# A change to a kernel

A Trainium2 kernel in raw Bass. Each change is traced through the code before it is run; then its result is given, and at the end why.

## The kernel

This version passes the check below. Parts that the changes do not touch are left out, as marked.

~~~python
from contextlib import ExitStack
import numpy as np
import concourse.bass as bass
from concourse import mybir
F32 = mybir.dt.float32
BF16 = mybir.dt.bfloat16
ALU = mybir.AluOpType
ACT = mybir.ActivationFunctionType
AX_X = mybir.AxisListType.X
P = 128
Q_PARTS = (0, 0, 1, 0, 2, 1)
K_PARTS = (0, 1, 0, 2, 0, 1)
# ... lines 13 to 17 left out
B_IDENT, B_DENOM, B_SCORE, B_MAX1, B_EXP1, B_PICK = 0, 128, 256, 384, 512, 640
# ... lines 19 to 36 left out
        for part in range(3):
# ... lines 38 to 42 left out
    def wait_ge(self, sem, value):
        name = sem.name
        if value > self.passed.get(name, 0):
            self.e.wait_ge(sem, value)
            self.passed[name] = value
def semaphores(nc, ctx, stage, names):
    return {n: ctx.enter_context(nc.semaphore(f"{stage}_{n}")) for n in names.split()}
class Net:
    def __init__(self, nc, ctx, B, L, D):
        self.nc, self.B, self.L, self.D = nc, B, L, D
        self.T = L // P
        sb = lambda n, s, d=F32: ctx.enter_context(nc.sbuf_tensor(n, s, d))
        self.x = sb("x", [P, B * self.T, D])
        self.cf = sb("const_f_sb", [P, F_COLS])
        self.cb = sb("const_b_sb", [P, B_COLS], BF16)
# ... lines 58 to 64 left out
        self.ident = self.cf[:, F_IDENT:F_IDENT + P]
        self.ones = self.cf[:, F_ONES:F_ONES + P]
        self.ident_b = self.cb[:, B_IDENT:B_IDENT + P]
    def xb(self, b):
        return self.x[:, b * self.T:(b + 1) * self.T, :]
    def mask(self, at):
# ... lines 71 to 86 left out
H, HD = 16, 16
HALF = 8
GROUP = 4
STACK = 6 * HD
TWO_ONES = float(np.array([0x3F803F80], np.uint32).view(np.float32)[0])
# ... lines 92 to 94 left out
    for pair in range(2):
# ... lines 96 to 101 left out
UNITS = units_of_group()
N_UNITS = len(UNITS)
PAIR_UNITS = N_UNITS // 2
HALF_UNITS = 2 * N_UNITS
WHERE = {(h, ib): (u, off) for u, segs in enumerate(UNITS) for h, ib, off in segs}
ATTEND = ((3,), (2,), (1, 0))
BACK_LAG = 10
TURN_SLOT = 3
S_BUFS, INV_BUFS, PROB_BUFS = 11, 3, 13
M_BUFS = 5
STATS_AT, XN_AT, TURN_AT, SPLIT_AT, GATHER_AT, VALUES_AT, SUFFIX_AT = 0, (1, 2), (2, 3), 4, 14, (15, 16), (17, 18)
GROUP_AT, ROW_AT = (9, 13), 14
def width(segs):
    return max(off + (ib + 1) * P for _, ib, off in segs)
def m_col(h, ib):
    return (h % 2) * 4 + ib
def attended_by(n):
# ... lines 119 to 127 stand in the diff
                     ks[0:rows, s, hh, 0:w], start=(k == 0), stop=mask is None, skip_group_check=True)
        if mask is not None:
# ... lines 130 to 136 stand in the diff
            for h in range(GROUP):
# ... lines 138 to 144 stand in the diff
    order = []
    for n in range(total + HALF_UNITS):
        half, at = divmod(n, HALF_UNITS)
        if n % PAIR_UNITS == TURN_SLOT and 0 < n // PAIR_UNITS <= total // PAIR_UNITS:
            order.append(("maxima", n // PAIR_UNITS - 1))
        for k in range(2):
            if at == GROUP_AT[k] and half:
                order.append(("group", 2 * half - 2 + k))
        if half and half % 2 == 0 and ROW_AT <= at < ROW_AT + 4:
            order.append((("turned", "projected")[(at - ROW_AT) % 2], half // 2 - 1, (at - ROW_AT) // 2))
    return {use: i + 1 for i, use in enumerate(order)}
class AttentionWeights:
    def __init__(self, net, ctx, kind, args):
        self.net, self.kind, self.args = net, kind, args
        sb = lambda n, s: ctx.enter_context(net.nc.sbuf_tensor(f"{kind}_{n}", s, F32))
        D = net.D
# ... lines 161 to 166 left out
        self.sem = ctx.enter_context(net.nc.semaphore(f"{kind}_weights_loaded"))
# ... lines 168 to 192 left out
    net.x_loaded = [ctx.enter_context(nc.semaphore(f"x{b}_loaded")) for b in range(net.B)]
# ... lines 194 to 217 left out
def ratio_prep(b, what):
    order = ["x0", "x1"] + [f"{k}{m}" for m in range(2) for k in ("q", "nq", "k", "nk", "va", "vb")]
    return len(order) * b + order.index(what) + 1
def ratio_attention(net, w):
    nc, B, L, D, T = net.nc, net.B, net.L, net.D, net.T
    halves, total = 2 * B, 2 * B * HALF_UNITS
    post = post_uses(total)
    with ExitStack() as ctx:
        s = semaphores(nc, ctx, "ratio", RATIO_SEMS)
        sb = lambda n, sh, d=F32: ctx.enter_context(nc.sbuf_tensor(f"ratio_{n}", sh, d))
        qs = sb("q_stack", [P, 2, HALF, L], BF16)
        ks = sb("k_stack", [P, 2, HALF, L], BF16)
# ... lines 230 to 233 left out
        values_ones = sb("v_ones", [P, 2, T, HALF, 32])
        prob = sb("prob", [P, PROB_BUFS, L])
        o_group = sb("o_group", [P, 2, L])
        o_tok = sb("o_tok", [P, T, D])
        oT = sb("o_T", [P, 2, L // 2])
        rec = sb("rec_den", [P, T, GROUP])
        mx = sb("max_cols", [P, M_BUFS, 8])
        neg = sb("neg_max", [P, M_BUFS, 8])
        m_rest = sb("m_rest", [P, 2, 8])
        m_parts = sb("m_parts", [P, M_BUFS, 3, 8], BF16)
        mT = sb("m_T", [24, M_BUFS, P], BF16)
# ... lines 245 to 252 left out
        den_bank, dot_banks, exp_banks, o_bank, prep_bank, post_bank = bk[0], bk[1:3], bk[3:5], bk[5], bk[6], bk[7]
        sides = "qk"
        gathered = lambda half: (s[f"gathered{half % 2}"], 16 * 14 * (half // 2 + 1))
        def pe(q):
            e = q.e
            def turn_x(b, pair):
                use = ratio_prep(b, f"x{pair}")
# ... lines 260 to 276 left out
            def values(half, pair):
                b, m = divmod(half, 2)
                q.wait_ge(s["prep_read"], ratio_prep(b, f"v{'ab'[pair]}{m}") - 1)
                for tt in range(2):
                    t = 2 * pair + tt
                    for c in range(2):
                        i = e.matmul(prep_bank[:, tt * P:(tt + 1) * P], xnT[:, c, t * P:(t + 1) * P],
                                     w.w_in[:, c, 2 * D + m * P:2 * D + (m + 1) * P], start=(c == 0), stop=(c == 1))
                i.then_inc(s["prep_filled"])
# ... lines 286 to 289 left out
            def dots(n):
# ... lines 291 to 293 left out
            def shift(n):
# ... lines 295 to 318 left out
            def turn_group(g):
                q.wait_ge(s["o_group"], g + 1)
                q.wait_ge(s["post_read"], post["group", g] - 1)
                for t in range(T):
                    i = e.transpose(post_bank[:, t * P:(t + 1) * P], o_group[:, g % 2, t * P:(t + 1) * P], net.ident)
                i.then_inc(s["post_filled"])
# ... lines 325 to 379 left out
            def exponential(n):
                wd = width(UNITS[n % N_UNITS])
                q.wait_ge(s["shifted"], n + 1)
                if n >= PROB_BUFS:
                    q.wait_ge(s["attended"], attended_by(n - PROB_BUFS))
                e.activation(prob[:, n % PROB_BUFS, 0:wd], exp_banks[n % 2][:, 0:wd], ACT.Exp).then_inc(s["prob"])
# ... lines 386 to 409 left out
            def keep_row(b, pair):
                q.wait_ge(s["post_filled"], post["turned", b, pair])
                e.activation(oT[:, :, :], post_bank[:, :].rearrange("p (c t) -> p c t", c=2), ACT.Copy).then_inc(s["post_read"])
# ... lines 413 to 435 left out
        def dve(q):
# ... lines 437 to 465 left out
            def values(half, pair):
                b, m = divmod(half, 2)
                by_head = lambda a: a.rearrange("p (h d) -> p h d", h=HALF)
                q.wait_ge(w.sem, w.loaded)
                q.wait_ge(s["v_ones"], 1)
                q.wait_ge(s["prep_filled"], ratio_prep(b, f"v{'ab'[pair]}{m}"))
                q.wait_ge(s["attended"], 3 * (2 * half - 2))
                for tt in range(2):
                    i = e.tensor_tensor(values_ones[:, half % 2, 2 * pair + tt, :, 0:HD], by_head(prep_bank[:, tt * P:(tt + 1) * P]),
                                        by_head(w.bias_v[:, m * P:(m + 1) * P]), ALU.add)
                i.then_inc(s["prep_read"])
# ... lines 477 to 496 left out
                    e.tensor_scalar(neg[:, ms, :], mx[:, ms, :], -1.0, None, ALU.mult).then_inc(s["m_neg"])
# ... lines 498 to 501 left out
                    e.tensor_copy(part(0), neg[:, ms, :]).then_inc(s["m_hi"])
                if step == 2:
                    q.wait_ge(s["m_hi"], pair + 1)
                    e.tensor_tensor(m_rest[:, 0, :], neg[:, ms, :], part(0), ALU.subtract).then_inc(s["m_rest0"])
                if step == 3:
                    q.wait_ge(s["m_rest0"], pair + 1)
                    e.tensor_copy(part(1), m_rest[:, 0, :]).then_inc(s["m_mid"])
                if step == 4:
                    q.wait_ge(s["m_mid"], pair + 1)
                    e.tensor_tensor(m_rest[:, 1, :], m_rest[:, 0, :], part(1), ALU.subtract).then_inc(s["m_rest1"])
                if step == 5:
                    q.wait_ge(s["m_rest1"], pair + 1)
                    e.tensor_copy(part(2), m_rest[:, 1, :]).then_inc(s["m_lo"])
# ... lines 515 to 517 left out
                e.tensor_copy(mT[:, pair % M_BUFS, :], post_bank[0:24, 0:P // 2].bitcast(BF16)).then_inc(s["post_read"])
# ... lines 519 to 522 left out
                e.tensor_copy(o_group[:, g % 2, :], o_bank[:, :]).then_inc(s["o_group"])
            def finish_group(g):
# ... lines 525 to 536 left out
            def add_row(b, pair):
                xs = net.x[:, b * T + 2 * pair:b * T + 2 * pair + 2, :]
                q.wait_ge(s["post_filled"], post["projected", b, pair])
                q.wait_ge(s["x_bias"], b + 1)
                e.tensor_tensor(xs, post_bank[:, :].rearrange("p (t d) -> p t d", t=2), xs, ALU.add).then_inc(s["post_read"])
# ... lines 542 to 557 left out
            for n in range(total + HALF_UNITS):
                half, at = divmod(n, HALF_UNITS)
                pair, i = divmod(n, PAIR_UNITS)
                splits = 0 < pair <= total // PAIR_UNITS and i < 2
# ... lines 562 to 583 left out
                g, part = divmod(n - BACK_LAG - N_UNITS, N_UNITS)
# ... lines 585 to 614 left out
        def sp(q):
# ... lines 616 to 629 left out
            def gather(half):
                st, sem = half % 2, gathered(half)[0]
# ... lines 632 to 657 left out
        with nc.Block() as block:
# ... lines 659 to 667 left out
            @block.gpsimd
            def _(e):
                pool(Seq(e))
# ... lines 671 to 709 stand in the diff
                     for c in "qk"]
# ... lines 711 to 717 stand in the diff
            def turn_x(b, pair):
                q.wait_ge(s["xn"], 2 * b + pair + 1)
                q.wait_ge(s["prep_read"], zeroed_prep(b, f"x{pair}") - 1)
                turn_blocks(e, prep_bank, lambda t: xn[:, t % 2, :], pair, net.ident).then_inc(s["prep_filled"])
            def project(half, side):
                b, m = divmod(half, 2)
                q.wait_ge(w.sem, w.loaded)
                q.wait_ge(s["prep_read"], zeroed_prep(b, f"{sides[side]}{m}") - 1)
                e.matmul(prep_bank[:, :], w.w_in[:, side, :], xnT[:, m, :], start=True, stop=True).then_inc(s["prep_filled"])
            def values(half, pair):
                b, m = divmod(half, 2)
                q.wait_ge(s["prep_read"], zeroed_prep(b, f"v{'ab'[pair]}{m}") - 1)
                for tt in range(2):
                    t = 2 * pair + tt
                    i = e.matmul(prep_bank[:, tt * P:(tt + 1) * P], xnT[:, m, t * P:(t + 1) * P], w.w_in[:, 2, :],
                                 start=True, stop=True)
                i.then_inc(s["prep_filled"])
            def suffix_sums(b, pair):
                q.wait_ge(s["v_flat"], 4 * b + 4)
                q.wait_ge(s["prep_read"], zeroed_prep(b, f"s{pair}") - 1)
                for tt in range(2):
                    ib = 2 * pair + tt
                    for jb in range(ib, T):
                        upper = net.cf[:, F_TRI:F_TRI + P] if jb == ib else net.ones
                        i = e.matmul(prep_bank[:, tt * 256:(tt + 1) * 256], upper, v_flat[:, jb, :],
                                     start=(jb == ib), stop=(jb == T - 1))
                i.then_inc(s["prep_filled"])
# ... lines 745 to 779 stand in the diff
                q.wait_ge(s["post_read"], post["turned", b, pair] - 1)
                turn_blocks(e, post_bank, lambda t: o_tok[:, t, :], pair, net.ident).then_inc(s["post_filled"])
            def project_row(b, pair):
                q.wait_ge(s["post_read"], post["projected", b, pair] - 1)
                for tt in range(2):
                    for c in range(2):
                        i = e.matmul(post_bank[:, tt * D:(tt + 1) * D], oT[:, c, tt * P:(tt + 1) * P],
                                     w.w_o[:, c, :], start=(c == 0), stop=(c == 1))
                i.then_inc(s["post_filled"])
            def prepare(half, at):
                b, m = divmod(half, 2)
                if m == 0 and at in TURN_AT:
                    turn_x(b, TURN_AT.index(at))
                if SPLIT_AT <= at < SPLIT_AT + 2:
                    project(half, at - SPLIT_AT)
                if at in VALUES_AT:
                    values(half, VALUES_AT.index(at))
                if m == 1 and at in SUFFIX_AT:
# ... lines 798 to 804 stand in the diff
                if half + 1 < halves:
# ... lines 806 to 824 stand in the diff
                cols = slice(b * T, (b + 1) * T)
                q.wait_ge(s["bn_aggr"], b + 1)
                e.activation(net.rstd[:, cols], net.mean_var[:, cols, 1], ACT.Ln, bias=net.eps_ln[:, :]).then_inc(s["log_var"])
                q.wait_ge(s["log_var"], b + 1)
                e.activation(net.rstd[:, cols], net.rstd[:, cols], ACT.Exp, scale=-0.5).then_inc(s["rstd"])
            def keep_x(b, pair):
                q.wait_ge(s["prep_filled"], zeroed_prep(b, f"x{pair}"))
                e.activation(xnT[:, :, pair * 256:(pair + 1) * 256],
                             prep_bank[:, :].rearrange("p (c t) -> p c t", c=2), ACT.Copy).then_inc(s["prep_read"])
            def split(half, side):
                b, m = divmod(half, 2)
                q.wait_ge(w.sem, w.loaded)
                q.wait_ge(s["prep_filled"], zeroed_prep(b, f"{sides[side]}{m}"))
                q.wait_ge(s[f"parts_{sides[side]}"], 16 * half)
                e.activation(parts[:, side, 0, :], prep_bank[:, :], ACT.Identity, bias=w.bias_qk[:, side:side + 1]).then_inc(s["hi"])
            def keep_suffix(b, pair):
                q.wait_ge(s["prep_filled"], zeroed_prep(b, f"s{pair}"))
                q.wait_ge(s["masked_part"], 4 * (b - 1))
# ... lines 843 to 863 stand in the diff
            def prepare(half, at):
                b, m = divmod(half, 2)
                if m == 0 and at == STATS_AT:
                    root(b)
                if m == 0 and at in TURN_AT:
                    keep_x(b, TURN_AT.index(at))
                if SPLIT_AT <= at < SPLIT_AT + 2:
                    split(half, at - SPLIT_AT)
                if m == 1 and at in SUFFIX_AT:
                    keep_suffix(b, SUFFIX_AT.index(at))
# ... lines 874 to 890 stand in the diff
            e = q.e
            def normal(b, pair):
                q.wait_ge(s["rstd"], b + 1)
                q.wait_ge(s["bn_aggr"], b + 1)
                q.wait_ge(s["prep_filled"], zeroed_prep(b, "x0") if pair else zeroed_prep(b - 1, "x1") if b else 0)
                for tt in range(2):
                    t = b * T + 2 * pair + tt
                    i = e.tensor_scalar(xn[:, tt, :], net.x[:, t, :], net.mean_var[:, t, 0:1],
                                        net.rstd[:, t:t + 1], ALU.subtract, ALU.mult)
# ... lines 900 to 909 left out
            def values(half, pair):
                b, m = divmod(half, 2)
                q.wait_ge(w.sem, w.loaded)
                q.wait_ge(s["v_ones"], 1)
                q.wait_ge(s["prep_filled"], zeroed_prep(b, f"v{'ab'[pair]}{m}"))
                q.wait_ge(s["attended"], 3 * (2 * half - 2))
                q.wait_ge(s["v_flat"], 2 * (half - 2) + pair + 1)
                for tt in range(2):
                    i = e.tensor_tensor(values_ones[:, half % 2, 2 * pair + tt, :, 0:HD], by_head(prep_bank[:, tt * P:(tt + 1) * P]),
                                        by_head(w.bias_v[:, m * P:(m + 1) * P]), ALU.add)
                i.then_inc(s["prep_read"])
# ... lines 921 to 959 stand in the diff
                out = o_tok[:, :, gb * 64:(gb + 1) * 64].rearrange("p t (h d) -> p t h d", h=GROUP)
                sums, cnt = num[:, g % 2, :, :, :], c_cnt[:, g % 2, :, :]
                q.wait_ge(s["post_filled"], post["group", g])
                q.wait_ge(s["masked_part"], g + 1)
                q.wait_ge(s["o_tok"], g)
                e.tensor_tensor(rec[:, :, :], view[:, :, :, HD], cnt, ALU.add).then_inc(s["den_sum"])
                e.tensor_tensor(sums, view[:, :, :, 0:HD], sums, ALU.add).then_inc(s["post_read"])
                q.wait_ge(s["den_sum"], g + 1)
                e.reciprocal(rec[:, :, :], rec[:, :, :]).then_inc(s["rec_den"])
                q.wait_ge(s["rec_den"], g + 1)
                q.wait_ge(s["post_read"], post["group", g])
                if b:
                    q.wait_ge(s["post_filled"], post["turned", b - 1, 1])
                e.tensor_tensor(out, sums, rec[:, :, :].unsqueeze(3).to_broadcast([P, T, GROUP, HD]), ALU.mult).then_inc(s["o_tok"])
            def add_row(b, pair):
                xs = net.x[:, b * T + 2 * pair:b * T + 2 * pair + 2, :]
                q.wait_ge(s["post_filled"], post["projected", b, pair])
                q.wait_ge(s["x_bias"], b + 1)
                e.tensor_tensor(xs, post_bank[:, :].rearrange("p (t d) -> p t d", t=2), xs, ALU.add).then_inc(s["post_read"])
            def prepare(half, at):
                b, m = divmod(half, 2)
                if m == 0 and at == STATS_AT:
                    net.row_stats(q, b, net.stats_in, s["bn_stats"], s["bn_aggr"])
                if m == 0 and at in XN_AT:
                    normal(b, XN_AT.index(at))
                if SPLIT_AT <= at < SPLIT_AT + 2:
# ... lines 986 to 1014 stand in the diff
            e = q.e
            def split(half, side):
                q.wait_ge(s["mid"], 2 * half + side + 1)
                e.tensor_tensor(parts[:, side, 2, :], rest[:, :], parts[:, side, 1, :], ALU.subtract).then_inc(s["lo"])
            def flat_values(half, pair):
                b, m = divmod(half, 2)
                q.wait_ge(s["prep_read"], zeroed_prep(b, f"v{'ab'[pair]}{m}"))
                q.wait_ge(s["prep_filled"], zeroed_prep(b - 1, "s1") if b else 0)
                for tt in range(2):
                    t = 2 * pair + tt
                    i = e.tensor_copy(by_head(v_flat[:, t, m * P:(m + 1) * P]), values_ones[:, half % 2, t, :, 0:HD])
                i.then_inc(s["v_flat"])
            def masked_part(g):
                b, gb = divmod(g, 4)
                q.wait_ge(s["c_masked"], 2 * g + 2)
# ... lines 1030 to 1061 stand in the diff
            e = q.e
            def send_parts(half, side):
                q.wait_ge(s["lo"], 2 * half + side + 1)
                q.wait_ge(s["hi"], 2 * half + side + 1)
                if half >= 2:
                    q.wait_ge(*gathered(half - 2))
# ... lines 1068 to 1094 stand in the diff
                sp(Seq(e))
            @block.scalar
            def _(e):
# ... lines 1098 to 1116 left out
        self.net, self.args = net, args
        sb = lambda n, s: ctx.enter_context(net.nc.sbuf_tensor(f"ternary_{n}", s, F32))
        self.up = sb("w_up_T", [P, 2, F])
        self.down = sb("w_down_T", [P, FC, net.D])
def lowrank_feed_forward(net, args, ternary, zeroed):
    nc, B, L, D, T = net.nc, net.B, net.L, net.D, net.T
    n_slots = B * FC
    PREP_AT = {"xa": 1, "xb": 2, "rank": 3}
    W_FIRST, TURNS = 17, 16
# ... lines 1126 to 1130 left out
    order = [(0, "xa"), (0, "xb"), (0, "rank")]
    for n in range(n_slots):
        b, f = divmod(n, FC)
        for what, at in PREP_AT.items():
# ... lines 1135 to 1141 left out
    prep = {use: i + 1 for i, use in enumerate(order)}
    post = lambda b, pair: 2 * b + pair + 1
    with ExitStack() as ctx:
        sb = lambda n, s, d=F32: ctx.enter_context(nc.sbuf_tensor(n, s, d))
# ... lines 1146 to 1148 left out
        scale = sb("lowrank_x_scale", [P, B * T])
# ... lines 1150 to 1166 left out
        h_banks, prep_bank, post_bank, down_banks = bk[0:2], bk[2], bk[3], bk[4:8]
# ... lines 1168 to 1305 left out
                e.tensor_tensor(xs, post_bank[:, :].rearrange("p (t d) -> p t d", t=2), xs, ALU.add).then_inc(s["post_read"])
# ... lines 1307 to 1326 left out
                e.tensor_tensor(net.xb(b), net.xb(b), b2[:, :].unsqueeze(1).to_broadcast([P, T, D]), ALU.add).then_inc(s["x_bias"])
# ... lines 1328 to 1383 left out
    nc, B, L, D, T = net.nc, net.B, net.L, net.D, net.T
    n_slots = B * FC
    with ExitStack() as ctx:
        sb = lambda n, s, d=F32: ctx.enter_context(nc.sbuf_tensor(f"ternary_{n}", s, d))
        s = semaphores(nc, ctx, "ternary", """std scale rms xn turned xnT up gelu h_squared h_summed down h_rows h_rms
            h_rms_eps h_scale x_added stored""")
        scale = sb("x_scale", [P, B * T])
# ... lines 1391 to 1395 left out
        total = sb("square_sum", [P, 2, L])
        hs = sb("h_scale", [P, 2, T])
        bk = net.banks
        h_banks, prep_bank, post_bank, down_banks = bk[0:2], bk[2], bk[3], bk[4:8]
# ... lines 1400 to 1507 left out
            e.tensor_tensor(scale[:, :], scale[:, :], rms[:, :], ALU.mult).then_inc(s["scale"])
# ... lines 1509 to 1555 left out
def two_layer_kernel(nc, a, out):
    B, L, D = a["L0_attn_x"].shape
    with ExitStack() as ctx:
        net = Net(nc, ctx, B, L, D)
# ... lines 1560 to 1589 left out
~~~

## The check

Each version is built for the chip and then run in the instruction-level simulator with its race detector on. The run must end, and the outputs must be finite and agree with the reference within bounds. A version can fail by a data race, a semaphore race, a deadlock, NaN or inf, wrong values, a read of memory that it has not written, or a refusal by the build. The simulator fills memory that was never written with NaN and refuses most reads of bytes that still belong to an earlier tile.

## Change 1, to the kernel above

~~~diff
--- before.py
+++ after.py
@@ -119,9 +119,9 @@
     g, u = divmod(n, N_UNITS)
     part = max(k for k, blocks in enumerate(ATTEND) for _, ib, _ in UNITS[u] if ib in blocks)
     return 3 * g + part + 1
-def product(e, net, n, bank, qs, ks, rows, mask):
+def product(e, net, n, bank, qs, ks, rows, mask, stacks=2):
     g, u = divmod(n, N_UNITS)
-    s = (g // 2) % 2
+    s = (g // 2) % stacks
     for k, (h, ib, off) in enumerate(UNITS[u]):
         w, hh = (ib + 1) * P, (g % 2) * GROUP + h
         i = e.matmul(bank[:, off:off + w], qs[0:rows, s, hh, ib * P:(ib + 1) * P],
@@ -130,7 +130,7 @@
             i = e.matmul(bank[:, off + w - P:off + w], net.ident_b, net.mask(mask),
                          start=False, stop=True, skip_group_check=True)
     return i
-def attend(e, g, part, o_bank, values_ones, prob):
+def attend(e, g, part, o_bank, values_ones, prob, bufs=PROB_BUFS):
     vs, base = (g // 2) % 2, g * N_UNITS
     for ib in ATTEND[part]:
         for jb in range(ib + 1):
@@ -138,7 +138,7 @@
                 u, off = WHERE[h, ib]
                 i = e.matmul(o_bank[32 * h:32 * h + 32, ib * P:(ib + 1) * P],
                              values_ones[:, vs, jb, (g % 2) * GROUP + h, :],
-                             prob[:, (base + u) % PROB_BUFS, off + jb * P:off + (jb + 1) * P],
+                             prob[:, (base + u) % bufs, off + jb * P:off + (jb + 1) * P],
                              start=(jb == 0), stop=(jb == ib), skip_group_check=True)
     return i
 def post_uses(total):
@@ -671,39 +671,62 @@
             @block.tensor
             def _(e):
                 pe(Seq(e))
+ZEROED_LAG = 16
+FOLD_PROBS = 11
+STACKS, FOLDS, TURNED = 3, 8, 3
+FOLD_ROWS = 3
+F_GATHER_AT = 10
+GROUPS_FROM, ROWS_FROM = ZEROED_LAG + N_UNITS + 5, ZEROED_LAG + 4 * N_UNITS + 7
+def group_at(n, groups):
+    g, at = divmod(n - GROUPS_FROM, N_UNITS)
+    return g if at == 0 and 0 <= g < groups else None
+def row_at(n, rows):
+    b, at = divmod(n - ROWS_FROM, 2 * HALF_UNITS)
+    return (b, at) if at < 4 and 0 <= b < rows else (None, None)
+def fold_uses(total):
+    order = []
+    for n in range(total + 3 * HALF_UNITS):
+        if n % PAIR_UNITS == TURN_SLOT and 0 < n // PAIR_UNITS <= total // PAIR_UNITS:
+            order.append(("maxima", n // PAIR_UNITS - 1))
+        if group_at(n, total // N_UNITS) is not None:
+            order.append(("group", group_at(n, total // N_UNITS)))
+        b, at = row_at(n, total // HALF_UNITS // 2)
+        if b is not None:
+            order.append((("turned", "projected")[at % 2], b, at // 2))
+    return {use: i + 1 for i, use in enumerate(order)}
 ZEROED_SEMS = """bn_stats bn_aggr out_stats out_aggr log_var rstd xn prep_filled prep_read hi mid lo
-    parts_q parts_k gathered0 gathered1 v_ones v_flat dots maxima m_neg c_masked m_hi m_rest0 m_mid m_rest1 m_lo
-    post_filled post_read shifted prob attended o_group masked_part den_sum rec_den o_tok x_bias"""
+    parts_q parts_k gathered0 gathered1 gathered2 v_ones v_flat k_ones dots maxima m_zero m_neg c_masked m_hi m_rest m_mid m_lo
+    m_folded0 m_folded1 m_folded2 m_folded3 post_filled post_read shifted prob attended o_group masked_part den_sum rec_den o_tok x_bias"""
 def zeroed_prep(b, what):
     order = ["x0", "x1"] + [f"{k}{m}" for m in range(2) for k in ("q", "k", "va", "vb")] + ["s0", "s1"]
     return len(order) * b + order.index(what) + 1
 def zeroed_attention(net, w):
     nc, B, L, D, T = net.nc, net.B, net.L, net.D, net.T
     halves, total = 2 * B, 2 * B * HALF_UNITS
-    post = post_uses(total)
+    post = fold_uses(total)
     with ExitStack() as ctx:
         s = semaphores(nc, ctx, "zeroed", ZEROED_SEMS)
         sb = lambda n, sh, d=F32: ctx.enter_context(nc.sbuf_tensor(f"zeroed_{n}", sh, d))
-        qs = sb("q_stack", [P, 2, HALF, L], BF16)
-        ks = sb("k_stack", [P, 2, HALF, L], BF16)
+        qs = sb("q_stack", [P, STACKS, HALF, L], BF16)
+        ks = sb("k_stack", [P, STACKS, HALF, L], BF16)
         xnT = sb("xn_T", [P, 2, L])
         xn = sb("xn", [P, 2, D])
         parts = sb("parts", [P, 2, 3, L], BF16)
         rest = sb("rest", [P, L])
         values_ones = sb("v_ones", [P, 2, T, HALF, 32])
-        prob = sb("prob", [P, PROB_BUFS, L])
-        o_group = sb("o_group", [P, 2, L])
+        prob = sb("prob", [P, FOLD_PROBS, L])
+        o_group = sb("o_group", [P, L])
         o_tok = sb("o_tok", [P, T, D])
         oT = sb("o_T", [P, 2, L // 2])
         rec = sb("rec_den", [P, T, GROUP])
-        mx = sb("max_cols", [P, M_BUFS, 8])
-        neg = sb("neg_max", [P, M_BUFS, 8])
-        m_rest = sb("m_rest", [P, 2, 8])
-        m_parts = sb("m_parts", [P, M_BUFS, 3, 8], BF16)
-        mT = sb("m_T", [24, M_BUFS, P], BF16)
+        mx = sb("max_cols", [P, FOLDS, 8])
+        neg = sb("neg_max", [P, FOLDS, 8])
+        m_rest = sb("m_rest", [P, 8])
+        m_parts = sb("m_parts", [P, TURNED, P], BF16)
+        mT = sb("m_T", [8 * FOLD_ROWS, TURNED, P], BF16)
         v_flat = sb("v_flat", [P, T, D])
         suffix = sb("v_suffix", [P, 2, T, D])
-        c_masked = sb("c_masked", [P, M_BUFS, 8])
+        c_masked = sb("c_masked", [P, FOLDS, 8])
         num = sb("numer", [P, 2, T, GROUP, HD])
         c_cnt = sb("c_count", [P, 2, T, GROUP])
         part_dram = [[nc.dram_tensor(f"zeroed_parts_{c}{i}", [3, P, L], BF16, kind="Internal").ap() for i in range(2)]
@@ -711,7 +734,8 @@
         bk = net.banks
         dot_banks, exp_banks, o_bank, prep_bank, post_bank = bk[0:3], bk[3:5], bk[5], bk[6], bk[7]
         sides = "qk"
-        gathered = lambda half: (s[f"gathered{half % 2}"], 16 * 12 * (half // 2 + 1))
+        gathered = lambda half: (s[f"gathered{half % STACKS}"], 16 * 12 * (half // STACKS + 1))
+        folded = lambda pair: (s[f"m_folded{pair % 4}"], 16 * FOLD_ROWS * (pair // 4 + 1))
         by_head = lambda a: a.rearrange("p (h d) -> p h d", h=HALF)
         def pe(q):
             e = q.e
@@ -745,35 +769,31 @@
             def dots(n):
                 q.wait_ge(*gathered(n // HALF_UNITS))
                 q.wait_ge(s["maxima"], n - 2)
-                product(e, net, n, dot_banks[n % 3], qs, ks, STACK, B_MAX1).then_inc(s["dots"])
+                product(e, net, n, dot_banks[n % 3], qs, ks, STACK, B_MAX1, STACKS).then_inc(s["dots"])
             def shift(n):
                 g, u = divmod(n, N_UNITS)
-                pair, bank, st = n // PAIR_UNITS, exp_banks[n % 2], (g // 2) % 2
-                q.wait_ge(s["post_read"], post["maxima", pair])
+                pair, bank, st = n // PAIR_UNITS, exp_banks[n % 2], (g // 2) % STACKS
+                q.wait_ge(*folded(pair))
                 q.wait_ge(s["prob"], n - 1)
                 first = True
                 for h, ib, off in UNITS[u]:
-                    wd, hh, c = (ib + 1) * P, (g % 2) * GROUP + h, m_col(h, ib)
+                    wd, hh = (ib + 1) * P, (g % 2) * GROUP + h
                     for jb in range(ib + 1):
-                        e.matmul(bank[:, off + jb * P:off + (jb + 1) * P], ks[0:STACK, st, hh, jb * P:(jb + 1) * P],
-                                 qs[0:STACK, st, hh, ib * P:(ib + 1) * P], start=first, stop=False, skip_group_check=True)
+                        e.matmul(bank[:, off + jb * P:off + (jb + 1) * P], ks[0:STACK + FOLD_ROWS, st, hh, jb * P:(jb + 1) * P],
+                                 qs[0:STACK + FOLD_ROWS, st, hh, ib * P:(ib + 1) * P], start=first, stop=False, skip_group_check=True)
                         first = False
-                    e.matmul(bank[:, off:off + wd], net.cb[0:24, B_PICK + c * P:B_PICK + (c + 1) * P],
-                             mT[:, pair % M_BUFS, :].unsqueeze(1).to_broadcast([24, ib + 1, P]),
-                             start=False, stop=False, skip_group_check=True)
                     i = e.matmul(bank[:, off + wd - P:off + wd], net.ident_b, net.mask(B_EXP1),
                                  start=False, stop=True, skip_group_check=True)
                 i.then_inc(s["shifted"])
             def turn_maxima(pair):
                 q.wait_ge(s["m_lo"], pair + 1)
                 q.wait_ge(s["post_read"], post["maxima", pair] - 1)
-                e.transpose(post_bank[0:24, 0:P // 2].bitcast(BF16),
-                            m_parts[:, pair % M_BUFS, :, :].rearrange("p r c -> p (r c)"), net.ident_b).then_inc(s["post_filled"])
+                e.transpose(post_bank[:, 0:P // 2].bitcast(BF16), m_parts[:, pair % TURNED, :], net.ident_b).then_inc(s["post_filled"])
             def turn_group(g):
                 q.wait_ge(s["o_group"], g + 1)
                 q.wait_ge(s["post_read"], post["group", g] - 1)
                 for t in range(T):
-                    i = e.transpose(post_bank[:, t * P:(t + 1) * P], o_group[:, g % 2, t * P:(t + 1) * P], net.ident)
+                    i = e.transpose(post_bank[:, t * P:(t + 1) * P], o_group[:, t * P:(t + 1) * P], net.ident)
                 i.then_inc(s["post_filled"])
             def turn_row(b, pair):
                 q.wait_ge(s["o_tok"], 4 * b + 4)
@@ -798,7 +818,7 @@
                     suffix_sums(b, SUFFIX_AT.index(at))
             for at in range(HALF_UNITS):
                 prepare(0, at)
-            for n in range(total + HALF_UNITS):
+            for n in range(total + 3 * HALF_UNITS):
                 half, at = divmod(n, HALF_UNITS)
                 if n < total:
                     dots(n)
@@ -806,19 +826,20 @@
                     prepare(half + 1, at)
                 if n % PAIR_UNITS == TURN_SLOT and 0 < n // PAIR_UNITS <= total // PAIR_UNITS:
                     turn_maxima(n // PAIR_UNITS - 1)
-                if half and at in GROUP_AT:
-                    turn_group(2 * half - 2 + GROUP_AT.index(at))
-                if half and half % 2 == 0 and ROW_AT <= at < ROW_AT + 4:
-                    pair, projected = divmod(at - ROW_AT, 2)
-                    (project_row if projected else turn_row)(half // 2 - 1, pair)
-                if 0 <= n - BACK_LAG < total:
-                    shift(n - BACK_LAG)
-                g, part = divmod(n - BACK_LAG - N_UNITS, N_UNITS)
+                g = group_at(n, total // N_UNITS)
+                if g is not None:
+                    turn_group(g)
+                b, step = row_at(n, B)
+                if b is not None:
+                    (project_row if step % 2 else turn_row)(b, step // 2)
+                if 0 <= n - ZEROED_LAG < total:
+                    shift(n - ZEROED_LAG)
+                g, part = divmod(n - ZEROED_LAG - N_UNITS, N_UNITS)
                 if 0 <= g < total // N_UNITS and part < len(ATTEND):
                     q.wait_ge(s["prob"], (g + 1) * N_UNITS)
                     q.wait_ge(s["prep_read"], zeroed_prep(g // 4, f"vb{g // 2 % 2}"))
                     q.wait_ge(s["o_group"], g)
-                    attend(e, g, part, o_bank, values_ones, prob).then_inc(s["attended"])
+                    attend(e, g, part, o_bank, values_ones, prob, FOLD_PROBS).then_inc(s["attended"])
         def act(q):
             e = q.e
             def root(b):
@@ -843,21 +864,21 @@
                 e.activation(suffix[:, b % 2, 2 * pair:2 * pair + 2, :], prep_bank[:, :].rearrange("p (t d) -> p t d", t=2),
                              ACT.Copy).then_inc(s["prep_read"])
             def masked_weight(pair):
-                ms = pair % M_BUFS
+                ms = pair % FOLDS
                 q.wait_ge(s["m_neg"], pair + 1)
-                q.wait_ge(s["masked_part"], (pair - M_BUFS) // 2 + 1)
+                q.wait_ge(s["masked_part"], (pair - FOLDS) // 2 + 1)
                 e.activation(c_masked[:, ms, :], neg[:, ms, :], ACT.Exp, scale=0.25).then_inc(s["c_masked"])
             def exponential(n):
                 wd = width(UNITS[n % N_UNITS])
                 q.wait_ge(s["shifted"], n + 1)
-                if n >= PROB_BUFS:
-                    q.wait_ge(s["attended"], attended_by(n - PROB_BUFS))
-                e.activation(prob[:, n % PROB_BUFS, 0:wd], exp_banks[n % 2][:, 0:wd], ACT.Exp, scale=0.25).then_inc(s["prob"])
+                if n >= FOLD_PROBS:
+                    q.wait_ge(s["attended"], attended_by(n - FOLD_PROBS))
+                e.activation(prob[:, n % FOLD_PROBS, 0:wd], exp_banks[n % 2][:, 0:wd], ACT.Exp, scale=0.25).then_inc(s["prob"])
             def keep_group(g):
                 q.wait_ge(s["attended"], 3 * g + 3)
-                if g >= 2:
-                    q.wait_ge(s["post_filled"], post["group", g - 2])
-                e.activation(o_group[:, g % 2, :], o_bank[:, :], ACT.Copy).then_inc(s["o_group"])
+                if g:
+                    q.wait_ge(s["post_filled"], post["group", g - 1])
+                e.activation(o_group[:, :], o_bank[:, :], ACT.Copy).then_inc(s["o_group"])
             def keep_row(b, pair):
                 q.wait_ge(s["post_filled"], post["turned", b, pair])
                 e.activation(oT[:, :, :], post_bank[:, :].rearrange("p (c t) -> p c t", c=2), ACT.Copy).then_inc(s["post_read"])
@@ -874,17 +895,18 @@
             e.preload_act_table_set("natural_log_exp_and_others")
             for at in range(HALF_UNITS):
                 prepare(0, at)
-            for n in range(total + HALF_UNITS):
+            for n in range(total + 3 * HALF_UNITS):
                 half, at = divmod(n, HALF_UNITS)
-                if n % PAIR_UNITS == 0 and 0 < n <= total:
+                if n % PAIR_UNITS == 2 and 0 < n // PAIR_UNITS <= total // PAIR_UNITS:
                     masked_weight(n // PAIR_UNITS - 1)
                 if half + 1 < halves:
                     prepare(half + 1, at)
-                if half and half % 2 == 0 and at in (ROW_AT, ROW_AT + 2):
-                    keep_row(half // 2 - 1, (at - ROW_AT) // 2)
-                if 0 <= n - BACK_LAG < total:
-                    exponential(n - BACK_LAG)
-                g, part = divmod(n - BACK_LAG - N_UNITS, N_UNITS)
+                b, step = row_at(n, B)
+                if b is not None and step % 2 == 0:
+                    keep_row(b, step // 2)
+                if 0 <= n - ZEROED_LAG < total:
+                    exponential(n - ZEROED_LAG)
+                g, part = divmod(n - ZEROED_LAG - N_UNITS, N_UNITS)
                 if 0 <= g < total // N_UNITS and part == len(ATTEND) - 1:
                     keep_group(g)
         def dve(q):
@@ -921,39 +943,15 @@
             def maxima(n):
                 pair, bank = n // PAIR_UNITS, dot_banks[n % 3]
                 q.wait_ge(s["dots"], n + 1)
-                q.wait_ge(s["m_neg"], pair - M_BUFS + 1)
+                q.wait_ge(s["m_neg"], pair - FOLDS + 1)
                 for h, ib, off in UNITS[n % N_UNITS]:
                     c = m_col(h, ib)
-                    i = e.tensor_reduce(mx[:, pair % M_BUFS, c:c + 1], bank[:, off:off + (ib + 1) * P], AX_X, ALU.max)
+                    i = e.tensor_reduce(mx[:, pair % FOLDS, c:c + 1], bank[:, off:off + (ib + 1) * P], AX_X, ALU.max)
                 i.then_inc(s["maxima"])
-            def split_maxima(pair, step):
-                ms = pair % M_BUFS
-                part = lambda k: m_parts[:, ms, k, :]
-                if step == 0:
-                    q.wait_ge(s["maxima"], (pair + 1) * PAIR_UNITS)
-                    q.wait_ge(s["c_masked"], pair - M_BUFS + 1)
-                    e.tensor_scalar(neg[:, ms, :], mx[:, ms, :], 0.0, -1.0, ALU.max, ALU.mult).then_inc(s["m_neg"])
-                if step == 1:
-                    q.wait_ge(s["m_neg"], pair + 1)
-                    if pair >= M_BUFS:
-                        q.wait_ge(s["post_filled"], post["maxima", pair - M_BUFS])
-                    e.tensor_copy(part(0), neg[:, ms, :]).then_inc(s["m_hi"])
-                if step == 2:
-                    q.wait_ge(s["m_hi"], pair + 1)
-                    e.tensor_tensor(m_rest[:, 0, :], neg[:, ms, :], part(0), ALU.subtract).then_inc(s["m_rest0"])
-                if step == 3:
-                    q.wait_ge(s["m_rest0"], pair + 1)
-                    e.tensor_copy(part(1), m_rest[:, 0, :]).then_inc(s["m_mid"])
-                if step == 4:
-                    q.wait_ge(s["m_mid"], pair + 1)
-                    e.tensor_tensor(m_rest[:, 1, :], m_rest[:, 0, :], part(1), ALU.subtract).then_inc(s["m_rest1"])
-                if step == 5:
-                    q.wait_ge(s["m_rest1"], pair + 1)
-                    e.tensor_copy(part(2), m_rest[:, 1, :]).then_inc(s["m_lo"])
             def keep_maxima(pair):
                 q.wait_ge(s["post_filled"], post["maxima", pair])
-                q.wait_ge(s["shifted"], (pair + 1 - M_BUFS) * PAIR_UNITS)
-                e.tensor_copy(mT[:, pair % M_BUFS, :], post_bank[0:24, 0:P // 2].bitcast(BF16)).then_inc(s["post_read"])
+                q.wait_ge(*folded(pair - TURNED))
+                e.tensor_copy(mT[:, pair % TURNED, :], post_bank[0:8 * FOLD_ROWS, 0:P // 2].bitcast(BF16)).then_inc(s["post_read"])
             def finish_group(g):
                 b, gb = divmod(g, 4)
                 view = post_bank[:, :].rearrange("p (t h c) -> p t h c", t=T, h=GROUP)
@@ -986,29 +984,25 @@
                     split(half, at - SPLIT_AT)
                 if at in VALUES_AT:
                     values(half, VALUES_AT.index(at))
+            e.memset(ks[STACK:P, :, :, :].rearrange("p s h t -> p (s h t)").bitcast(F32), TWO_ONES).then_inc(s["k_ones"])
             for at in range(HALF_UNITS):
                 prepare(0, at)
-            for n in range(total + HALF_UNITS):
+            for n in range(total + 3 * HALF_UNITS):
                 half, at = divmod(n, HALF_UNITS)
                 pair, i = divmod(n, PAIR_UNITS)
-                splits = 0 < pair <= total // PAIR_UNITS and i < 2
-                if splits:
-                    split_maxima(pair - 1, 3 * i)
                 if n < total:
                     maxima(n)
-                if splits:
-                    split_maxima(pair - 1, 3 * i + 1)
-                    split_maxima(pair - 1, 3 * i + 2)
                 if half + 1 < halves:
                     prepare(half + 1, at)
                 if i == TURN_SLOT and 0 < pair <= total // PAIR_UNITS:
                     keep_maxima(pair - 1)
-                if half and at in GROUP_AT:
-                    finish_group(2 * half - 2 + GROUP_AT.index(at))
-                if half and half % 2 == 0 and at in (ROW_AT + 1, ROW_AT + 3):
-                    b = half // 2 - 1
-                    add_row(b, (at - ROW_AT) // 2)
-                    if at == ROW_AT + 3:
+                g = group_at(n, total // N_UNITS)
+                if g is not None:
+                    finish_group(g)
+                b, step = row_at(n, B)
+                if b is not None and step % 2:
+                    add_row(b, step // 2)
+                    if step == 3:
                         q.wait_ge(s["post_read"], post["projected", b, 1])
                         net.row_stats(q, b, net.stats_out, s["out_stats"], s["out_aggr"])
         def pool(q):
@@ -1030,32 +1024,55 @@
                 q.wait_ge(s["prep_read"], zeroed_prep(b, "s1"))
                 q.wait_ge(s["o_tok"], g - 1)
                 for k in range(2):
-                    c = c_masked[:, (2 * g + k) % M_BUFS, :].rearrange("p (h t) -> p t h", h=2)
+                    c = c_masked[:, (2 * g + k) % FOLDS, :].rearrange("p (h t) -> p t h", h=2)
                     sums = suffix[:, b % 2, :, gb * 64 + k * 32:gb * 64 + (k + 1) * 32]
                     e.tensor_tensor(num[:, g % 2, :, 2 * k:2 * k + 2, :], sums.rearrange("p t (h d) -> p t h d", h=2),
                                     c.unsqueeze(3).to_broadcast([P, T, 2, HD]), ALU.mult)
                     i = e.tensor_tensor(c_cnt[:, g % 2, :, 2 * k:2 * k + 2], c,
                                         net.cf[:, F_COUNT:F_COUNT + T].unsqueeze(2).to_broadcast([P, T, 2]), ALU.mult)
                 i.then_inc(s["masked_part"])
+            def split_maxima(pair):
+                ms = pair % FOLDS
+                part = lambda k: m_parts[:, pair % TURNED, 8 * k:8 * k + 8]
+                q.wait_ge(s["maxima"], (pair + 1) * PAIR_UNITS)
+                q.wait_ge(s["c_masked"], pair - FOLDS + 1)
+                e.tensor_scalar(neg[:, ms, :], mx[:, ms, :], 0.0, -1.0, ALU.max, ALU.mult).then_inc(s["m_neg"])
+                q.wait_ge(s["m_neg"], pair + 1)
+                if pair >= TURNED:
+                    q.wait_ge(s["post_filled"], post["maxima", pair - TURNED])
+                else:
+                    q.wait_ge(s["m_zero"], 1)
+                e.tensor_copy(part(0), neg[:, ms, :]).then_inc(s["m_hi"])
+                q.wait_ge(s["m_hi"], pair + 1)
+                e.tensor_tensor(m_rest[:, :], neg[:, ms, :], part(0), ALU.subtract).then_inc(s["m_rest"])
+                q.wait_ge(s["m_rest"], pair + 1)
+                e.tensor_copy(part(1), m_rest[:, :]).then_inc(s["m_mid"])
+                q.wait_ge(s["m_mid"], pair + 1)
+                e.tensor_tensor(part(2), m_rest[:, :], part(1), ALU.subtract).then_inc(s["m_lo"])
             def prepare(half, at):
                 if SPLIT_AT <= at < SPLIT_AT + 2:
                     split(half, at - SPLIT_AT)
                 if at in VALUES_AT:
                     flat_values(half, VALUES_AT.index(at))
             e.memset(values_ones[:, :, :, :, HD:32], 1.0).then_inc(s["v_ones"])
+            q.wait_ge(s["v_ones"], 1)
+            e.memset(m_parts[:, :, :], 0.0).then_inc(s["m_zero"])
             for at in range(HALF_UNITS):
                 prepare(0, at)
-            for n in range(total + HALF_UNITS):
+            for n in range(total + 3 * HALF_UNITS):
                 half, at = divmod(n, HALF_UNITS)
+                pair, i = divmod(n, PAIR_UNITS)
+                if i == 1 and 0 < pair <= total // PAIR_UNITS:
+                    split_maxima(pair - 1)
                 if half + 1 < halves:
                     prepare(half + 1, at)
-                if half and half % 2 == 0 and at == ROW_AT:
-                    b = half // 2 - 1
+                b, step = row_at(n, B)
+                if step == 0:
                     q.wait_ge(w.sem, w.loaded)
                     q.wait_ge(s["xn"], 2 * b + 2)
                     e.tensor_tensor(net.xb(b), net.xb(b), w.bias_o[:, :].unsqueeze(1).to_broadcast([P, T, D]),
                                     ALU.add).then_inc(s["x_bias"])
-                g, part = divmod(n - BACK_LAG - N_UNITS, N_UNITS)
+                g, part = divmod(n - ZEROED_LAG - N_UNITS, N_UNITS)
                 if 0 <= g < total // N_UNITS and part == len(ATTEND) - 1:
                     masked_part(g)
         def sp(q):
@@ -1068,27 +1085,41 @@
                 e.dma_start(part_dram[side][half % 2].rearrange("r p t -> p r t"),
                             parts[:, side, :, :]).then_inc(s[f"parts_{sides[side]}"], 16)
             def gather(half):
-                st, sem = half % 2, gathered(half)[0]
+                st, dst, sem = half % 2, half % STACKS, gathered(half)[0]
                 for c in sides:
                     q.wait_ge(s[f"parts_{c}"], 16 * (half + 1))
-                q.wait_ge(s["dots"], (half - 1) * HALF_UNITS)
-                q.wait_ge(s["shifted"], (half - 1) * HALF_UNITS)
+                q.wait_ge(s["dots"], (half + 1 - STACKS) * HALF_UNITS)
+                q.wait_ge(s["shifted"], (half + 1 - STACKS) * HALF_UNITS)
                 for stack, side, order in ((qs, 0, Q_PARTS), (ks, 1, K_PARTS)):
                     for strip, part in enumerate(order):
-                        e.dma_start(stack[strip * HD:(strip + 1) * HD, st, :, :],
+                        e.dma_start(stack[strip * HD:(strip + 1) * HD, dst, :, :],
                                     part_dram[side][st][part].rearrange("(h d) t -> d h t", d=HD)).then_inc(sem, 16)
+            def fold(pair):
+                half, at = divmod(pair, 4)
+                if pair == 0:
+                    q.wait_ge(s["k_ones"], 1)
+                q.wait_ge(s["post_read"], post["maxima", pair])
+                q.wait_ge(s["shifted"], (pair + 1 - 4 * STACKS) * PAIR_UNITS)
+                if pair >= 4:
+                    q.wait_ge(s["shifted"], (pair - 4) * PAIR_UNITS + 1)
+                for k in range(FOLD_ROWS):
+                    e.dma_start(qs[STACK + k:STACK + k + 1, half % STACKS, 2 * at:2 * at + 2, :],
+                                mT[8 * k:8 * k + 8, pair % TURNED, :]).then_inc(folded(pair)[0], 16)
             def prepare(half, at):
                 if SPLIT_AT <= at < SPLIT_AT + 2:
                     send_parts(half, at - SPLIT_AT)
             for at in range(HALF_UNITS):
                 prepare(0, at)
             gather(0)
-            for n in range(total):
+            for n in range(total + HALF_UNITS):
                 half, at = divmod(n, HALF_UNITS)
+                pair, i = divmod(n, PAIR_UNITS)
                 if half + 1 < halves:
                     prepare(half + 1, at)
-                    if at == GATHER_AT:
+                    if at == F_GATHER_AT:
                         gather(half + 1)
+                if i == TURN_SLOT and 0 < pair <= total // PAIR_UNITS:
+                    fold(pair - 1)
         with nc.Block() as block:
             @block.sync
             def _(e):
~~~

### Trace

1. Hunks in order.
 - `product` gets `stacks=2`; `attend` gets `bufs`.
 - New constants: ZEROED_LAG 16 in place of BACK_LAG 10, FOLD_PROBS 11, STACKS 3, FOLDS 8, TURNED 3, FOLD_ROWS 3, F_GATHER_AT 10. New slot helpers `group_at`, `row_at`, `fold_uses`.
 - Semaphores: `gathered2`, `k_ones`, `m_zero`, `m_rest`, `m_folded0..3` in; `m_rest0`, `m_rest1` out.
 - Buffers: `qs`/`ks` get 3 slots, `prob` 11, `o_group` one; `m_parts` and `mT` get 3, `mx`/`neg`/`c_masked` 8.
 - PE: `shift` contracts 99 rows and drops the pick matmul; `turn_maxima` transposes 128 columns; loops are longer.
 - ACT: new slots and lag. DVE: `split_maxima` leaves, a `ks` memset arrives. Pool: `split_maxima` and an `m_parts` memset arrive. SP: `fold` arrives and `gather` uses 3 slots.

2. Loop sizes. `units_of_group` is left out. A head has blocks of 1+2+3+4 = 10 column blocks at T = 4. Four heads make 40, and at 4 blocks per 2 KiB bank that is N_UNITS = 10, PAIR_UNITS = 5, HALF_UNITS = 20. The old slots agree: with lag 10, group 1 finishes attending at n = 10+10+10+2 = 32, that is `at` 12 of half 1, and `GROUP_AT` gives 13 for turning it.

3. Fold layout. Does `mT[8 * k:8 * k + 8, ...]` land in the right heads? Row 8k+c has c = (h%2)*4+ib, so flat order is head, block, token. The target `qs[STACK + k, ..., 2*at:2*at+2, :]` is 2 heads × 512 in the same order, 1024 elements on each side. Whether the builder objects to [1,2,512] against [8,128] is not visible. The order is right.

4. Rows 96..98 of `ks` must be ones. `e.memset(ks[STACK:P, ...].bitcast(F32), TWO_ONES)` writes partitions 96..127 as pairs of bf16 1.0. SP waits `k_ones` before fold 0, and PE waits `folded(0)` before the first shift, so the read is ordered. The gathers write rows 0..95 only, which are disjoint.

5. Fold semaphore. For pair 0..2, `folded(pair - TURNED)` gives 48*(−1+1) = 0, so there is no wait. Pair 3 waits on fold 0 (48). Can fold p+4 mix its increments with fold p on one semaphore? `fold(p+4)` waits on `post_read` of keep_maxima(p+4); keep_maxima(p+3) had waited on folded(p). PE's own wait is covered by `(pair - 4) * PAIR_UNITS + 1`. Three DMAs at 16 make the full 48. The reuse of `qs` rows waits (pair−11)*5 shifts, which finishes pair p−12. Ordered.

6. `m_rest` has one slot on Pool. Is the rewrite for p+1 ordered after part(2) of p? Pool waits `maxima` 5p+10, so DVE ran maxima(5p+9), which follows keep_maxima(p), which waited for the transpose, which waited `m_lo` p+1. `m_parts` waits on the transpose of pair−3; `neg` waits on `c_masked`; `mx` waits on `m_neg`. These close. Pool touches only SBUF here.

7. `gather(h)` waits (h−2)*20 dots and shifts, so every reader of half h−3 is finished. `part_dram` keeps 2 slots, guarded by `gathered(half - 2)`. This closes.

8. The larger lag moves `attend`, but `VALUES_AT` is still (15, 16). When does `values_ones` become free? DVE `values(half, pair)` keeps `q.wait_ge(s["attended"], 3 * (2 * half - 2))`. Half 2 runs from the loop's `prepare(half + 1, at)` with half = 1: pair 0 at n = 35 and pair 1 at n = 36. It needs attended = 6, that is group 1 through part 2. Half 0 and half 1 need no positive value.

9. PE issues attend by `divmod(n - ZEROED_LAG - N_UNITS, N_UNITS)`. Group 0 has parts at n = 26, 27, 28, and group 1 at n = 36, 37, 38. So attended stands at 3 when PE enters n = 36, and reaches 6 only after n = 38. With the old lag, group 1 was at n = 30, 31, 32, before n = 35.

10. Can PE reach n = 38 while DVE stands at n = 35? Through `dots`: n = 36, 37, 38 need maxima 34, 35, 36, and DVE did `maxima(35)` before its `prepare`, so 36 units are done. That does not block. In PE's body at n = 36, `prepare(2, 16)` comes before the attend code and calls `values(2, 1)`, whose first line is `q.wait_ge(s["prep_read"], zeroed_prep(b, f"v{'ab'[pair]}{m}") - 1)`. With b = 1, m = 0 and pair = 1 this is the use "va0".

11. Use "va0" of b = 1 is read only by DVE `values(2, 0)`, whose `i.then_inc(s["prep_read"])` comes after the `attended` wait of 6. PE at n = 36 thus waits on DVE at n = 35, which waits on PE at n = 38. The engines' programs are in order, and the other `prep_read` increments, from ACT, belong to uses that precede va0 or wait on later `prep_filled` values. Could a later use fill the count? PE would have to fill it first, and PE is stopped. The cycle has no exit.

12. Does half 2 exist? `halves = 2 * B`, so it exists for B ≥ 2. The value of B is not printed. Three stack slots (halves) and the `b - 1` terms throughout suggest more than one batch row. If B were 1, this cycle would not arise.

13. Remaining places: `exponential` at FOLD_PROBS 11 waits `attended_by(n - 11)`. For n = 20 that is unit 9 of group 0, at most attended 3, issued by PE by n = 28, while shift 20 comes at n = 36. Safe. `o_group` with one slot: keep_group(g) waits for turn_group(g−1), at n = 10g+21 against keep at 10g+28. Safe. finish_group at 10g+31 follows masked_part at 10g+28.

14. Forecast: the folding path itself is ordered, but the later attend position overtakes the unmoved `VALUES_AT`. With two or more batch rows, PE at n = 36 and DVE at n = 35 should wait on each other on every schedule, before any later output exists. The doubt left is B and the left-out unit layout.

Verdict before the run: it deadlocks (chance of passing: 9 in 100).

### Result

The version deadlocked.

~~~text
DeadlockException: Deadlock detected!
simulate(): machine quiescent with 15 timeline(s) still parked — deadlock:
  Core 0: PE waits for ACT, ACT waits for PE.
  Core 0: PE is stuck at I-41166 (Matmult, kernel.py:756): zeroed_prep_read (Sem199) is 16 and must be >= 17. ACT I-32467 (Activation, kernel.py:864) would add 1, but comes 38 instructions after I-32399, where ACT is stuck; 175 more instructions would add to it.
  Core 0: ACT is stuck at I-32399 (Activation, kernel.py:876): zeroed_shifted (Sem226) is 20 and must be >= 21. PE I-41174 (Matmult, kernel.py:785) would add 1, but comes 7 instructions after I-41166, where PE is stuck; 619 more instructions would add to it.
  Core 0: PL is stuck at I-38671 (EventSemaphore, just before kernel.py:1019): zeroed_prep_read (Sem199) is 16 and must be >= 17. ACT I-32467 (Activation, kernel.py:864) would add 1, but comes 38 instructions after I-32399, where ACT is stuck; 175 more instructions would add to it.
  Core 0: DVE is stuck at I-34789 (EventSemaphore, just before kernel.py:940): zeroed_attended (Sem228) is 3 and must be >= 6. PE I-41191 (Matmult, kernel.py:139) would add 1, but comes 23
~~~

## Why change 1 failed

Another version passed the same check. Against the failing version (the hunks that bear on the fault; 4 others are left out):

~~~diff
--- before.py
+++ after.py
@@ -697,13 +697,33 @@
 ZEROED_SEMS = """bn_stats bn_aggr out_stats out_aggr log_var rstd xn prep_filled prep_read hi mid lo
     parts_q parts_k gathered0 gathered1 gathered2 v_ones v_flat k_ones dots maxima m_zero m_neg c_masked m_hi m_rest m_mid m_lo
     m_folded0 m_folded1 m_folded2 m_folded3 post_filled post_read shifted prob attended o_group masked_part den_sum rec_den o_tok x_bias"""
-def zeroed_prep(b, what):
-    order = ["x0", "x1"] + [f"{k}{m}" for m in range(2) for k in ("q", "k", "va", "vb")] + ["s0", "s1"]
-    return len(order) * b + order.index(what) + 1
+OWN_VALUES_AT, OWN_SUFFIX_AT = (0, 1), (7, 8)
+def zeroed_prep_uses(B):
+    order = []
+    def ahead(half, at):
+        b, m = divmod(half, 2)
+        if m == 0 and at in TURN_AT:
+            order.append((b, f"x{TURN_AT.index(at)}"))
+        if SPLIT_AT <= at < SPLIT_AT + 2:
+            order.append((b, f"{'qk'[at - SPLIT_AT]}{m}"))
+    for at in range(HALF_UNITS):
+        ahead(0, at)
+    for n in range(2 * B * HALF_UNITS):
+        half, at = divmod(n, HALF_UNITS)
+        b, m = divmod(half, 2)
+        if half + 1 < 2 * B:
+            ahead(half + 1, at)
+        if at in OWN_VALUES_AT:
+            order.append((b, f"v{'ab'[OWN_VALUES_AT.index(at)]}{m}"))
+        if m and at in OWN_SUFFIX_AT:
+            order.append((b, f"s{OWN_SUFFIX_AT.index(at)}"))
+    return {use: i + 1 for i, use in enumerate(order)}
 def zeroed_attention(net, w):
     nc, B, L, D, T = net.nc, net.B, net.L, net.D, net.T
     halves, total = 2 * B, 2 * B * HALF_UNITS
     post = fold_uses(total)
+    prep = zeroed_prep_uses(B)
+    zeroed_prep = lambda b, what: prep[b, what]
     with ExitStack() as ctx:
         s = semaphores(nc, ctx, "zeroed", ZEROED_SEMS)
         sb = lambda n, sh, d=F32: ctx.enter_context(nc.sbuf_tensor(f"zeroed_{n}", sh, d))
@@ -812,10 +832,11 @@
                     turn_x(b, TURN_AT.index(at))
                 if SPLIT_AT <= at < SPLIT_AT + 2:
                     project(half, at - SPLIT_AT)
-                if at in VALUES_AT:
-                    values(half, VALUES_AT.index(at))
-                if m == 1 and at in SUFFIX_AT:
-                    suffix_sums(b, SUFFIX_AT.index(at))
+            def prepare_own(half, at):
+                if at in OWN_VALUES_AT:
+                    values(half, OWN_VALUES_AT.index(at))
+                if half % 2 and at in OWN_SUFFIX_AT:
+                    suffix_sums(half // 2, OWN_SUFFIX_AT.index(at))
             for at in range(HALF_UNITS):
                 prepare(0, at)
             for n in range(total + 3 * HALF_UNITS):
@@ -824,6 +845,8 @@
                     dots(n)
                 if half + 1 < halves:
                     prepare(half + 1, at)
+                if half < halves:
+                    prepare_own(half, at)
                 if n % PAIR_UNITS == TURN_SLOT and 0 < n // PAIR_UNITS <= total // PAIR_UNITS:
                     turn_maxima(n // PAIR_UNITS - 1)
                 g = group_at(n, total // N_UNITS)
@@ -982,8 +1008,9 @@
                     normal(b, XN_AT.index(at))
                 if SPLIT_AT <= at < SPLIT_AT + 2:
                     split(half, at - SPLIT_AT)
-                if at in VALUES_AT:
-                    values(half, VALUES_AT.index(at))
+            def prepare_own(half, at):
+                if at in OWN_VALUES_AT:
+                    values(half, OWN_VALUES_AT.index(at))
             e.memset(ks[STACK:P, :, :, :].rearrange("p s h t -> p (s h t)").bitcast(F32), TWO_ONES).then_inc(s["k_ones"])
             for at in range(HALF_UNITS):
                 prepare(0, at)
@@ -994,6 +1021,8 @@
                     maxima(n)
                 if half + 1 < halves:
                     prepare(half + 1, at)
+                if half < halves:
+                    prepare_own(half, at)
                 if i == TURN_SLOT and 0 < pair <= total // PAIR_UNITS:
                     keep_maxima(pair - 1)
                 g = group_at(n, total // N_UNITS)
~~~

`ZEROED_LAG = 16` replaced `BACK_LAG = 10`, delaying attend, while `VALUES_AT` stayed (15, 16). With 10 units per group, PE issues the last attend part of group 1 at n = 28 + 10 = 38; under lag 10 it was n = 32.

DVE reaches `values(2, 0)` at n = 35 and waits `attended` ≥ 3 * (2 * 2 - 2) = 6; only group 0 is attended, so the message shows 3. PE at n = 36 runs `prepare` before `shift` and `attend`. Its `values(2, 1)`, use "vb0" of b = 1 (number 18), needs `prep_read` ≥ 17, the read of "va0" that DVE withholds; the message shows 16. So PE never issues shift 20, ACT's exponential 20 waits for `shifted` 21, and Pool waits for the same `prep_read` 17.

The repair takes `values` out of `prepare` into `prepare_own` at (0, 1) of its own half. Half h then starts at n = 20h, after the required attend at 20h − 2; before, it started at 20h − 5. `zeroed_prep_uses` recounts the bank's uses in the new order. This is a cure. The code's own semaphore waits form the cycle, so a chip would hang too (not run).

The trace in hindsight. The forecast was right. Steps 8 to 11 decided it: the `attended` wait of 6, group 1 attending at n = 36 to 38, and PE stopped at n = 36. Step 10 is true of the awaited read but not of the call's own use in "With b = 1, m = 0 and pair = 1 this is the use "va0"": pair 1 gives "vb0", use 12 + 5 + 1 = 18, whose wait of 17 is for the read of "va0". Step 11's cycle stands, but not all the other `prep_read` increments are "from ACT": DVE's `values` adds one for every value use, and those after "va0" lie behind its stop. Step 2 inferred 10 units from left-out code and step 12 left B open; a `prep_read` wait of 17 exceeds the 12 uses of one batch row, so B is at least 2, and `shifted` 20 at PE's stop fits the slot arithmetic.

To carry over. When a software pipeline's lag grows, recompute for every producer that reuses a buffer the slot at which its last reader is issued, and check that no in-order engine must pass the producer's slot's wait before issuing that reader.
